# A change to a kernel

A Trainium2 kernel in raw Bass. Each change is traced through the code before it is run; then its result is given, and at the end why.

## The inputs

From the reference program:

~~~python
kernel_name = 'mk_cond_resid_d2_seqx_r4_99b236'
~~~

The reference program's inputs, by name, type and shape:

~~~text
x: float32 [32, 64, 1024]
itok_B_2_6: int32 [32]
condB_codebook: float32 [32]
L0_cond_W_gate: float32 [2752, 1024]
L0_cond_W_up: float32 [2752, 1024]
L0_cond_W_down: float32 [1024, 2752]
L0_cond_A_gate: float32 [1, 16, 16, 1024]
L0_cond_B_gate: float32 [1, 16, 2752, 16]
L0_cond_A_up: float32 [1, 16, 16, 1024]
L0_cond_B_up: float32 [1, 16, 2752, 16]
L0_cond_A_down: float32 [1, 16, 16, 2752]
L0_cond_B_down: float32 [1, 16, 1024, 16]
L1_cond_weight: float32 [1024, 1024]
L1_cond_scale_log: float32 [1024, 8, 1]
L1_cond_lora_A: float32 [64, 1024]
L1_cond_lora_B: float32 [1024, 64]
~~~

## The kernel

This version passes the check below. Parts that the changes do not touch are left out, as marked.

~~~python
import concourse.bass as bass
from concourse import mybir
from contextlib import ExitStack
F32 = mybir.dt.float32
F32R = mybir.dt.float32r
I32 = mybir.dt.int32
U8 = mybir.dt.uint8
ALU = mybir.AluOpType
ACT = mybir.ActivationFunctionType
AX = mybir.AxisListType
P = 128
BATCH, SEQ, H = 32, 64, 1024
F = 2752
RANK, NADAPT = 16, 16
LRANK = 64
NCODE = 32
TG = 512
NG = BATCH * SEQ // TG
BG = TG // SEQ
NPAIR = BG // 2
NB = 3
KT = H // P
NT = F // P
FREST = F - NT * P
FT = NT + 1
FC = 3
HT = H // P
HALF_TG = TG // 2
WARM = 11
EARLY = 6
UNIT = KT * P
# ... lines 32 to 37 stand in the diff
SLOTS = 4
LN_B = FT + HT
PIECES = [(256 * i, 256) for i in range(5)] + [(1280, 384), (1664, 384)]
QCOLS = sum(w for _, w in PIECES)
QW = max(w for _, w in PIECES)
NQ = len(PIECES) * NG
assert QCOLS * NG == KT * H and U_FFN % SLOTS == 0
NPIECE = len(PIECES)
BUFFERS = 2
MID = NCODE // 2
QSTEPS = 5 + 2 * (NCODE - 1) + 4
EXP_STEPS = 27
SETUP_STEPS = 4 + 10 + 2 * 5 + 1
HALF = float(0.5)
LOG2E = 1.4426950408889634
LN2_HI, LN2_LO = 0.693359375, -2.12194440e-4
EXP_POLY = [1.9875691500e-4, 1.3981999507e-3, 8.3334519073e-3, 4.1665795894e-2, 1.6666665459e-1,
            5.0000001201e-1]
ROUND = 12582912.0
def build(nc, x_in, idx_in, code_in, w_in, agu_in, bgu_in, ad_in, bd_in, qw_in, slog_in, qa_in, qb_in,
          mask_gu_in, out):
    ctx = ExitStack()
    with ctx:
        def sb(name, shape, dt=F32):
            return ctx.enter_context(nc.sbuf_tensor(name, shape, dt))
        def sem(name):
            return ctx.enter_context(nc.semaphore(name))
        def dram(name, shape):
            return nc.dram_tensor(name, shape, F32, kind="Internal").ap()
        agu_g = dram("agu_gathered", [NG, 2, P, 2, 4, KT * RANK])
# ... lines 68 to 77 left out
        w_hi = sb("w_hi", [P, SLOTS, UNIT], F32R)
        w_lo = sb("w_lo", [P, SLOTS, UNIT], F32R)
        w_raw = sb("w_raw", [P, 2, UNIT])
# ... lines 81 to 105 left out
        idx_f = x1[0:1, 0, TG - 2 * BATCH:TG].rearrange("p (a n) -> p a n", a=2)
        idx = sb("idx", [1, BATCH], I32)
        def f32(ap):
            return ap.bitcast(F32)
        w_first = gated[:, :, :].rearrange("p a n -> p (a n)")
        b_second = x_raw.rearrange("p a (b n) -> p (a b) n", n=2 * P)[:, 0:NB, :]
        HALVES = (slice(0, UNIT // 2), slice(UNIT // 2, UNIT))
        FIRST_PARTS = (slice(0, 1), slice(1, 2), slice(2, 4), slice(4, 6), slice(6, KT))
        e_all = x1[:, :, :].rearrange("p a n -> p (a n)").rearrange("p (b n) -> p b n", n=KT * H // P)
        e_scale, e_recip, sn, sr, sp_, s1, s2 = (e_all[:, i, :] for i in range(7))
        sx = e_scale
        def bank(name):
            return ctx.enter_context(nc.psum_tensor(name, [P, TG], F32))
        gate_ps = [bank("gate_ps0"), bank("gate_ps1")]
        up_ps = [bank("up_ps0"), bank("up_ps1")]
        t_wide = ctx.enter_context(nc.psum_tensor("t_wide", [P, 2 * TG], F32))
        t_ps = t_wide[:, 0:TG]
        out_ps = [t_wide[:, TG:2 * TG], bank("out_ps1")]
        td_ps = [t_ps, gate_ps[0]]
        code_ps = bank("code_ps")[:, 0:NCODE]
        idx_loaded, code_loaded, masks_loaded = sem("idx_loaded"), sem("code_loaded"), sem("masks_loaded")
        slog_loaded, scale_stored = sem("slog_loaded"), sem("scale_stored")
        a_gathered, b_gathered, d_gathered = sem("a_gathered"), sem("b_gathered"), sem("d_gathered")
        w_loaded = [sem("w_loaded0"), sem("w_loaded1")]
        x_loaded = [sem("x_loaded0"), sem("x_loaded1")]
        b_first_loaded = sem("b_first_loaded")
        w_first_loaded, a_first_rounded = sem("w_first_loaded"), sem("a_first_rounded")
        half_rounded, half_split = sem("half_rounded"), sem("half_split")
        zero_made, table_loaded, t_zeroed = sem("zero_made"), sem("table_loaded"), sem("t_zeroed")
        b_early_gathered, b_rest_gathered = sem("b_early_gathered"), sem("b_rest_gathered")
# ... lines 136 to 141 stand in the diff
        q_ab_rounded, q_ab_split = sem("q_ab_rounded"), sem("q_ab_split")
        x_first_loaded = [sem(f"x_first_loaded{i}") for i in range(len(FIRST_PARTS))]
        x1_loaded = sem("x1_loaded")
        exp_step = sem("exp_step")
        w_rounded, w_split = sem("w_rounded"), sem("w_split")
        x_rounded, x_split = sem("x_rounded"), sem("x_split")
        b_rounded, b_split = sem("b_rounded"), sem("b_split")
        silu_done, act_rounded = sem("silu_done"), sem("act_rounded")
        prod_done, act_split, evac_done = sem("prod_done"), sem("act_split"), sem("evac_done")
        t_masked_s, t_rounded_s, t_rest_s = sem("t_masked_s"), sem("t_rounded_s"), sem("t_rest_s")
        t_summed, t_lower = sem("t_summed"), sem("t_lower")
        t_hi_placed, t_lo_placed = sem("t_hi_placed"), sem("t_lo_placed")
        xsum_done = sem("xsum_done")
        x1_stored, x1_free = sem("x1_stored"), sem("x1_free")
        out_stored = [sem("out_stored0"), sem("out_stored1")]
        out_rest_stored = sem("out_rest_stored")
        unit_done, x_used, delta_done = sem("unit_done"), sem("x_used"), sem("delta_done")
        lora_done = sem("lora_done")
        q_step, weff_stored, piece_stored = sem("q_step"), sem("weff_stored"), sem("piece_stored")
        setup_step, idx_ready, scale_ready = sem("setup_step"), sem("idx_ready"), sem("scale_ready")
        def by_tile(w, slot):
            return w[:, slot, :].rearrange("p (k c) -> p k c", k=KT)
        def is_ad(at):
            return U_AD <= at < U_D
        NARROW = P // 2
        R0, R1, R2, R3 = (slice(32 * j, 32 * j + 32) for j in range(4))
        LEFT, RIGHT = slice(0, P), slice(P, 2 * P)
        B_LO_ROWS, B_LO_OF = slice(P // 2, P), slice(0, NB, 2)
        def lo_hi_place(t, pair):
            return t[R2 if pair % 2 == 0 else R3, 2 * (pair // 2), LEFT if pair % 2 == 0 else RIGHT]
# ... lines 172 to 175 left out
        def a_parts(c):
            for h, w in enumerate((w_hi, w_lo)):
                tiles = by_tile(w, c % SLOTS)
                hi, lo = tiles[:, :, 0:NARROW], tiles[:, :, NARROW:P]
                if is_ad(c):
                    raw = w_raw[:, c % 2, :].rearrange("p (h b k c) -> p h k b c", h=2, k=KT, c=RANK)[:, h, :, :, :]
                    yield hi.rearrange("p k (b c) -> p k b c", c=RANK), lo.rearrange("p k (b c) -> p k b c", c=RANK), raw
                else:
                    raw = w_raw[:, c % 2, :].rearrange("p (m h e k c) -> p h m k e c", m=2, h=2, k=KT, c=RANK)
                    for m in range(2):
                        rows = slice(2 * RANK * m, 2 * RANK * m + 2 * RANK)
                        yield (hi[:, :, rows].rearrange("p k (e c) -> p k e c", c=RANK),
                               lo[:, :, rows].rearrange("p k (e c) -> p k e c", c=RANK), raw[:, h, m, :, :, :])
        t_rest, t_lower_rows = gated[0:NARROW, 0, :], gated[0:NARROW, 1, :]
        def by_pair(t, s):
            return t[:, s * HALF_TG:(s + 1) * HALF_TG].rearrange("r (s n) -> r s n", s=2)
        def by_token(t, s, m):
            return t[0:NARROW, s * HALF_TG:(s + 1) * HALF_TG].rearrange("r (s m n) -> r s m n", s=2, n=SEQ)[:, :, m, :]
        def wide(row, s):
            return t_wide[row:row + NARROW, s * TG:(s + 1) * TG].rearrange("r (s w n) -> r s w n", s=2, w=2)
        def raw_by_tile(c, last):
            return w_raw[:, c % 2, :].rearrange("p (k c) -> p k c", k=KT)
        def loop(engine, end):
            return nc.Fori(0, end, engines=[engine.engine], hint_back_edge=True)
        block = ctx.enter_context(nc.Block())
        @block.sync
        def _(sp):
            def wait(semaphore, value):
                sp.wait_ge(semaphore, value)
                sp.nop(nofuse=True)
            def load_unit(c, half, src):
# ... lines 207 to 212 stand in the diff
                return ad_g[bass.ds(g, 1), s, :, :, :].rearrange("a p b n -> (a p) (b n)")
            def w_eff(o):
                return weff_d[:, :, o * P:(o + 1) * P]
            def load_x(m, j, src):
                wait(x_split, m - 1)
                sp.dma_start(x_raw[:, j % 2, :], src[:, j, :]).then_inc(x_loaded[j % 2], 16)
            def by_row(src, pairs):
                return src[:, :, pairs, :, :].rearrange("a t c r n -> r (a t c) n")
            def load_b(n, src, width):
                wait(b_split, n + 1)
                sp.dma_start(b_raw[R2, :, 0:width], by_row(src, slice(0, 3))).then_inc(b_loaded, 16)
                sp.dma_start(b_raw[R3, :, 0:width], by_row(src, slice(1, 4))).then_inc(b_loaded, 16)
                sp.dma_start(b_raw[R0, B_LO_OF, 0:width], by_row(src, slice(0, 4, 3))).then_inc(b_loaded, 16)
                sp.dma_start(b_raw[R1, B_LO_OF, 0:width], by_row(src, slice(0, 4, 3))).then_inc(b_loaded, 16)
                sp.dma_start(b_raw[0:64, 1, 0:width],
                             src[:, :, 1:3, :, :].rearrange("a t c r n -> (a t c r) n")).then_inc(b_loaded, 16)
            def adapter(g, b):
                return bass.ds(sp.value_load(idx[0:1, bass.ds(g * BG + b, 1)], min_val=0, max_val=NADAPT - 1), 1)
            def gather_a(g, s, b, one):
                sp.dma_start(agu_g[bass.ds(g, 1), bass.ds(s, 1), :, :, b, :].rearrange("a s p m n -> (a s p) m n"),
                             agu_in[one, :, :, :].rearrange("a p m n -> (a p) m n")).then_inc(a_gathered, 16)
            def gather_b(g, s, b, one, part=slice(0, FT), gathered=b_gathered):
                rows, pair = slice(b % 2 * RANK, b % 2 * RANK + RANK), bass.ds(s * 2 + b // 2, 1)
                sp.dma_start(bgu_g[bass.ds(g, 1), part, pair, rows, :].rearrange("a t c k n -> (a t) (c k) n"),
                             bgu_in[one, part, :, :].rearrange("a t k n -> (a t) k n")).then_inc(gathered, 16)
            def gather_d(g, s, b, one):
                rows, pair = slice(b % 2 * RANK, b % 2 * RANK + RANK), bass.ds(s * 2 + b // 2, 1)
                sp.dma_start(ad_g[bass.ds(g, 1), :, :, bass.ds(s * 4 + b, 1), :].rearrange("a t p b n -> (a t) p (b n)"),
                             ad_in[one, :, :, :].rearrange("a t p n -> (a t) p n")).then_inc(d_gathered, 16)
                sp.dma_start(bd_g[bass.ds(g, 1), :, pair, rows, :].rearrange("a t c k n -> (a t) (c k) n"),
                             bd_in[one, :, :, :].rearrange("a t k n -> (a t) k n")).then_inc(d_gathered, 16)
            sp.dma_start(idx_raw[:, :], idx_in).then_inc(idx_loaded, 16)
            for part, loaded in zip(FIRST_PARTS, x_first_loaded):
# ... lines 246 to 248 left out
                sp.dma_start(x_staged[:, part, :], x_in[0, :, part, :]).then_inc(loaded, 16)
            first += [adapter(0, b) for b in range(BG // 2, BG)]
            def load_a_first(s):
                c = U_A + s
                raw = w_raw[:, c % 2, :].rearrange("p (m b n) -> p m b n", m=2, b=BG // 2)
                wait(w_split, c - 1)
                for b in range(BG // 2):
                    sp.dma_start(raw[:, :, b, :],
                                 agu_in[first[s * (BG // 2) + b], :, :, :].rearrange("a p m n -> (a p) m n")).then_inc(w_loaded[c % 2], 16)
            load_a_first(0)
            load_a_first(1)
            def load_b_rows(raw, n, part, loaded):
                for b in part:
                    at = (R3 if b // 2 == 3 else R2).start + b % 2 * RANK
                    sp.dma_start(raw[at:at + RANK, min(b // 2, 2), :],
                                 bgu_in[first[b], n, :, :].rearrange("a r n -> (a r) n")).then_inc(loaded, 16)
            def copy_b(raw, copied):
                sp.dma_start(raw[R3, 0:2, :], raw[R2, 1:3, :]).then_inc(copied, 16)
                sp.dma_start(raw[R0, 0:2, :], raw[R2, 0:2, :]).then_inc(copied, 16)
                sp.dma_start(raw[R1, 0:2, :], raw[R2, 0:3:2, :]).then_inc(copied, 16)
            load_b_rows(b_raw, 0, range(BG), b_first_loaded)
            wait(x_split, 2)
            load_b_rows(b_second, 1, range(BG // 2), b_second_loaded)
            load_unit(5, 0, w_in[5 - U_P, :, :])
            wait(b_first_loaded, 16 * BG)
            copy_b(b_raw, b_loaded)
            load_b_rows(b_second, 1, range(BG // 2, BG), b_second_loaded)
            load_unit(6, 0, w_in[6 - U_P, :, :])
            wait(b_second_loaded, 16 * BG)
            copy_b(b_second, b_second_copied)
            for b in range(BG):
                if b == 1:
# ... lines 281 to 288 stand in the diff
                gather_b(0, b // 4, b % 4, first[b], slice(3, EARLY), b_early_gathered)
            def b_source(g, n):
                if n < FT:
                    return bgu_g[bass.ds(g, 1), n:n + 1, :, :, :]
                return bd_g[bass.ds(g, 1), n - FT:n - FT + 1, :, :, :]
            def ffn(g, last, first_group=False):
                half = g * (U_FFN // 2)
                def before(c):
                    if 41 <= c <= 5 + 2 * NT and c % 2 == 1:
                        q = (c - 5) // 2
                        load_b(g * LN_B + q, b_source(g, q), 2 * P)
                    if 52 <= c <= 73 and (c - 52) % 3 == 0:
                        n = FT + (c - 52) // 3
                        load_b(g * LN_B + n, b_source(g, n), P)
                    if 50 <= c <= 71 and (c - 50) % 3 == 0:
                        j = (c - 50) // 3
                        if last:
                            if j == 0:
                                wait(x1_stored, 16 * HT)
                            load_x((g + 1) * KT + j, j, x1_d[0, :, :, :])
                        else:
                            load_x((g + 1) * KT + j, j, x_in[bass.ds(g + 1, 1), :, :, :].rearrange("a p k n -> (a p) k n"))
                def unit(c):
# ... lines 312 to 317 stand in the diff
                        load_unit(c, half, w_in[c - U_P - FC, :, :])
                    elif last:
                        load_unit(c, half, w_eff(c - U_FFN))
                    elif c < U_FFN + U_A:
                        load_unit(c, half, w_in[c - U_FFN, :, :])
                    elif c < U_FFN + SLOTS:
                        load_unit(c, half, a_gu(g + 1, c - U_FFN - U_A))
                    else:
                        load_unit(c, half, w_in[c - U_FFN - U_P, :, :])
# ... lines 327 to 335 stand in the diff
                                wait(b_early_gathered, 16 * BG)
                            if first_group and i == 0 and k == 2 * (EARLY - 2):
                                wait(b_rest_gathered, 16 * BG)
                            load_b(g * LN_B + q,
                                   bgu_g[bass.ds(g, 1), bass.ds(q, 1), :, :, :], 2 * P)
                        if k % 4 == 1:
                            gather_d(g, i, k // 4, adapter(g, i * 4 + k // 4))
                        if k % 4 == 3 and not last:
                            one = adapter(g + 1, i * 4 + k // 4)
                            gather_a(g + 1, i, k // 4, one)
                            gather_b(g + 1, i, k // 4, one)
                        if first_group and i == 0 and k < BG:
                            gather_b(0, k // 4, k % 4, first[k], slice(EARLY, FT), b_rest_gathered)
                if first_group:
                    for i in range(2):
                        pairs(i)
                else:
                    with loop(sp, 2) as i:
                        pairs(i)
                wait(d_gathered, (g + 1) * (2 * 16 * BG))
                for c in range(40, U_FFN):
                    unit(c)
                if not last:
                    wait(a_gathered, (g + 1) * (16 * BG))
                for c in range(U_FFN, U_FFN + SLOTS):
                    if last:
                        wait_w_eff(c - U_FFN)
                    unit(c)
                if not last:
                    wait(b_gathered, (g + 1) * (16 * BG))
                    load_b((g + 1) * LN_B, b_source(g + 1, 0), 2 * P)
                    unit(U_FFN + 4)
                    unit(U_FFN + 5)
                    unit(U_FFN + 6)
                    load_b((g + 1) * LN_B + 1, b_source(g + 1, 1), 2 * P)
                    unit(U_FFN + 7)
# ... lines 372 to 374 left out
            def second(g, last):
                half = NG * (U_FFN // 2) + g * (HT // 2)
                def store(o, cols=slice(0, TG), extra=0, stored=None):
                    wait(evac_done, (NG + g) * HT + (o + 1 + BUFFERS + extra))
                    sp.dma_start(out[bass.ds(g, 1), o, :, cols].rearrange("a p n -> (a p) n"),
                                 x1[:, o % 2, cols]).then_inc(stored or out_stored[o % 2], 16)
                def load(c):
                    if c < HT:
                        wait_w_eff(c)
                    load_unit(c, half, w_eff(c % HT))
                load(SLOTS)
                load(SLOTS + 1)
# ... lines 387 to 390 left out
                for o in range(HT):
# ... lines 392 to 396 left out
                    c = SLOTS + 2 + o
                    if c < (HT if last else HT + SLOTS):
                        load(c)
                    if o < KT // 2 and not last:
                        part = slice(2 * o, 2 * o + 2)
                        sp.dma_start(x_staged[:, part, :],
                                     x1_d[bass.ds(g + 1, 1), :, part, :].rearrange("a p k n -> (a p) k n")).then_inc(x1_loaded, 16)
            ffn(0, False, True)
            with loop(sp, NG - 2) as g:
                ffn(g + 1, False)
            ffn(NG - 1, True)
            for credited in out_stored:
                sp.sem_inc(credited, 16)
            with loop(sp, NG - 1) as g:
# ... lines 411 to 416 left out
        def _(pool):
            def wait(semaphore, value):
                pool.wait_ge(semaphore, value)
                pool.nop(nofuse=True)
            def load_adapter(g, i, raw=q_b):
                at, width = PIECES[i]
                for rows in (slice(0, LRANK), slice(LRANK, 2 * LRANK)):
                    pool.dma_start(q_a[rows, :], qa_in[:, bass.ds(g * 8 + at // 256, 1), :].rearrange("r a n -> r (a n)")).then_inc(q_ab_loaded, 16)
# ... lines 425 to 482 left out
            def row(g, i, r):
                at, width = PIECES[i]
                return scale_row[r:r + 1, bass.ds(g * QCOLS + at, width)].to_broadcast([P, width])
            def load_piece(g, i):
                at, width = PIECES[i]
                pool.dma_start(q_w[:, 0:width], qw_in[:, bass.ds(g * QCOLS + at, width)]).then_inc(q_loaded, 16)
# ... lines 489 to 500 left out
                    wait(delta_done, n + 1)
                    load_adapter(*after)
                    wait(q_step, n * QSTEPS + (3 + QSTEPS))
                    load_piece(*after)
            def finish(g, last, i):
                n, (at, width) = g * NPIECE + i, PIECES[i]
                wait(q_step, n * QSTEPS + 2 * QSTEPS)
                if i + 1 < NPIECE:
                    load_scale(g, i + 1)
                elif not last:
                    load_scale(g + 1, 0)
                pool.dma_start(weff_flat[:, bass.ds(g * QCOLS + at, width)], q_out[:, 0:width]).then_inc(weff_stored, 16)
                wait(weff_stored, n * 16 + 16)
                pool.sem_inc(piece_stored, 1)
            def ffn(g, last):
                for i in range(5):
                    fetch_after(g, last, i)
                    finish(g, last, i)
                for i in range(5, NPIECE):
                    fetch_after(g, last, i)
                    for j in range((i - 5) * 4, (i - 5) * 4 + 4):
                        store_x1(g * HT + j, j, x1_d[bass.ds(g, 1), :, j, :].rearrange("a p n -> (a p) n"))
                    finish(g, last, i)
            wait(x_split, KT)
            load_piece(0, 0)
            load_scale(0, 0)
            with loop(pool, NG - 1) as g:
                ffn(g, False)
            ffn(NG - 1, True)
        @block.scalar
# ... lines 531 to 538 stand in the diff
                else:
                    done = copy(by_tile(w_hi, c % SLOTS), raw_by_tile(c, last))
                done.then_inc(w_rounded, 1)
            def round_x1(g, j):
                act.wait_ge(evac_done, (NG * HT + g * HT) + (j + 1 + BUFFERS))
                copy(x_hi[:, j, :], x_staged[:, j, :]).then_inc(x_rounded, 1)
            def round_b(n, width):
                act.wait_ge(b_loaded, 16 * (5 * n - 4))
                copy(b_stack[:, :, 0:width], b_raw[:, :, 0:width]).then_inc(b_rounded, 1)
            def round_ab(n, width, raw=q_b):
                act.wait_ge(q_ab_loaded, n * 64 + 64)
                copy(qa_stack[:, :], q_a[:, :]).then_inc(q_ab_rounded, 1)
                copy(qb_hi[:, 0:width], raw[:, 0:width]).then_inc(q_ab_rounded, 1)
            def lower_gu(g, s):
                act.wait_ge(unit_done, g * U_FFN + (U_A + s + 1))
                copy(by_pair(t_lower_rows, s), wide(NARROW, s)[:, :, 0, :]).then_inc(t_lower, 1)
            def round_gu(g, s):
                act.wait_ge(t_summed, 11 * g + 3 * s + 3)
                for m in range(2):
                    nc.scalar.activation(by_token(t_rounded, s, m), by_token(t_rest, s, m), ACT.Copy,
                                         scale=mask_gu[0:NARROW, BG // 2 + m:BG // 2 + m + 1]).then_inc(t_rounded_s, 1)
            def place_hi(g, s):
                act.wait_ge(t_rounded_s, 5 * g + 2 * s + 2)
                for m in range(2):
                    source = f32(by_pair(t_rounded[32 * m:32 * m + 32, :], s))
                    t = t_gu[:, m, :, :]
                    last = copy(t[R0, 0:2, LEFT] if s == 0 else t[R1, 1:3, RIGHT], source)
                    if s == 0 or m == 0:
                        for p in range(2):
                            last = copy(lo_hi_place(t, 2 * s + p), source[:, p, :])
                last.then_inc(t_hi_placed, 1)
            def place_d(g):
                for h in range(2):
                    copy(t_lower_rows[:, h * HALF_TG:(h + 1) * HALF_TG], td_ps[h][NARROW:P, 0:HALF_TG]).then_inc(t_lower, 1)
                act.wait_ge(t_masked_s, 3 * g + 3)
                copy(t_rounded[0:NARROW, :], t_masked[0:NARROW, :]).then_inc(t_rounded_s, 1)
                act.wait_ge(t_rounded_s, 5 * g + 5)
                halves = t_d[:, :, :].rearrange("r a n -> r (a n)").rearrange("r (a n) -> r a n", a=2)
                for p in range(2):
                    source = f32(t_rounded[32 * p:32 * p + 32, :].rearrange("r (s p n) -> r s p n", s=2, p=2)[:, :, p, :])
                    copy(t_d[(R2, R3)[p], B_LO_OF, (LEFT, RIGHT)[p]], source)
                    last = copy((halves[R1, :, 0:P], halves[R0, :, 2 * P:3 * P])[p], source)
                last.then_inc(t_hi_placed, 1)
            def silu_pair(q, k):
                act.wait_ge(act_split, q + 1)
                nc.scalar.activation(gated[:, k % 2, :], gate_ps[k % 2][:, :], ACT.Silu).then_inc(silu_done, 1)
            def round_act(q, k, dst):
                act.wait_ge(prod_done, q + 1 + BUFFERS)
                copy(dst, gated[:, k % 2:k % 2 + 1, :]).then_inc(act_rounded, 1)
            for c in (U_G0, U_UP0):
                act.dma_start(w_raw[:, c, :], w_in[c, :, :]).then_inc(w_loaded[c], 16)
            act.wait_ge(zero_made, 1)
            nc.scalar.activation(amax[:, :], amax[:, :], ACT.Silu).then_inc(table_loaded, 1)
            for part, loaded in zip(FIRST_PARTS, x_first_loaded):
                act.wait_ge(loaded, 16)
                for j in range(part.start, part.stop):
                    copy(x_hi[:, j, :], x_staged[:, j, :]).then_inc(x_rounded, 1)
                if part.start < 2:
                    act.wait_ge(w_loaded[part.start], 16)
                    for half in HALVES:
                        copy(w_hi[:, part.start, half], w_raw[:, part.start, half]).then_inc(half_rounded, 1)
                if part.start == 4:
                    act.dma_start(w_first, w_in[4 - U_P, :, :]).then_inc(w_first_loaded, 16)
            for c in (U_A, U_A + 1):
                act.wait_ge(w_loaded[c % 2], 16 * (1 + BG // 2))
                for hi, _, raw in a_parts(c):
                    copy(hi, raw).then_inc(a_first_rounded, 1)
# ... lines 606 to 612 stand in the diff
                if first:
                    act.wait_ge(w_first_loaded, 16)
                    copy(w_hi[:, 0, :], w_first).then_inc(w_rounded, 5)
                    act.wait_ge(w_split, 5)
                else:
                    round_unit(4, half)
                    round_b(g * LN_B, 2 * P)
                    done(U_UP0)
                    round_unit(5, half)
                lower_gu(g, 0)
                round_gu(g, 0)
                lower_gu(g, 1)
                if first:
                    act.wait_ge(t_zeroed, 1)
                place_hi(g, 0)
                round_gu(g, 1)
                if first:
                    act.wait_ge(b_loaded, 16 * 3)
                    act.wait_ge(b_first_last_copied, 16 * 2)
                    copy(b_stack[:, :, :], b_raw[:, :, :]).then_inc(b_rounded, 1)
                place_hi(g, 1)
                if first:
                    round_unit(5, half)
                round_unit(6, half)
                act.wait_ge(lora_done, g * FT + 1)
                if first:
                    act.wait_ge(b_second_copied, 16 * 3)
                    act.wait_ge(b_second_last_copied, 16 * 2)
                    copy(b_stack[:, :, :], b_second).then_inc(b_rounded, 1)
                else:
                    round_b(g * LN_B + 1, 2 * P)
                silu_pair(g * FT, 0)
# ... lines 645 to 651 stand in the diff
                    act.wait_ge(lora_done, g * FT + q + 1)
                def begin_piece(n, width):
                    act.wait_ge(setup_step, SETUP_STEPS)
                    act.wait_ge(delta_done, n + 1)
                    act.wait_ge(q_step, n * QSTEPS + QSTEPS)
                    nc.scalar.activation(q_delta[:, 0:width], t_ps[:, 0:width], ACT.Copy, scale=HALF)
                    copy(q_acc2[:, 0:width], code[:, MID:MID + 1].to_broadcast([P, width]))
                    copy(q_acc[:, 0:width], code[:, 0:1].to_broadcast([P, width])).then_inc(q_begun, 1)
                def pairs(i, at, b_first=(), ahead=False):
                    if ahead:
                        paired(1)
                        act.wait_ge(b_third_last_copied, 16 * 2)
                        round_b(2, 2 * P)
                        silu_pair(1, 1)
                    for k in range(8):
# ... lines 667 to 673 stand in the diff
                            q = i * 4 + (1 + k // 2)
                            if not ahead or k > 1:
                                paired(q)
# ... lines 677 to 683 stand in the diff
                            round_act(g * FT + q, 1 + k // 2, act_hi[:, bass.ds(q, 1), :])
                        if k == 4:
                            round_ab(g * NPIECE + i + 1, PIECES[at + 1][1])
                if first:
                    pairs(0, 0, (3,), True)
                    with loop(act, 3) as i:
                        pairs(i + 1, 0)
                else:
                    with loop(act, 4) as i:
                        pairs(i, 0)
                pairs(4, 4, (7,))
                done(44)
                round_unit(48, half)
                paired(NT)
                act.wait_ge(act_split, g * FT + NT + 1)
                nc.scalar.activation(gated[FREST:P, 1, :], gate_ps[1][0:FREST, :], ACT.Silu).then_inc(silu_done, 1)
                act.wait_ge(prod_done, g * FT + FT + BUFFERS)
                copy(act_hi[0:FREST, NT, :], gated[0:FREST, 1, :]).then_inc(act_rounded, 1)
                for v in (45, 46):
                    done(v)
                    round_unit(v + 4, half)
                done(47)
# ... lines 706 to 712 stand in the diff
                            j = it * 4 + k // 3
                            act.wait_ge(x_loaded[(k // 3) % 2], 16 * (g * 4 + it * 2 + (k // 3 // 2 + 1)))
                            act.wait_ge(xsum_done, g * HT + (j + 1))
                            copy(x_hi[:, slice(j, j + 1), :], x_raw[:, (k // 3) % 2:(k // 3) % 2 + 1, :]).then_inc(x_rounded, 1)
                        act.wait_ge(unit_done, base + it * 12 + (U_D + 1 + k))
                        if k % 3 == 0:
                            round_b(g * LN_B + it * 4 + (FT + k // 3), P)
                        round_unit(52 + it * 12 + k, half, last)
# ... lines 721 to 727 stand in the diff
                        for k in range(KT - 1):
                            act.wait_ge(x_used, g * (KT - 1) + (k + 1))
                            round_x1(g, k)
                    act.wait_ge(unit_done, base + (v + 1))
                    if v == HT - 1 and not last:
                        round_x1(g, v)
                    if v < HT - SLOTS or not last:
                        round_unit(SLOTS + v, half, True)
            opening(0, True)
            gate_up(0, True)
            with loop(act, NG - 1) as g:
                down(g, False)
                opening(g + 1)
                gate_up(g + 1)
            down(NG - 1, True)
            with loop(act, NG - 1) as g:
                second(g, False)
            second(NG - 1, True)
        @block.vector
        def _(dve):
            def step(n, ins):
                ins.then_inc(setup_step, 1)
                dve.wait_ge(setup_step, n)
            nc.vector.memset(amax[:, :], 0.0)
            nc.vector.memset(f32(t_rounded[:, :]), 0.0).then_inc(zero_made, 1)
            for credited in (prod_done, act_split, evac_done):
                dve.sem_inc(credited, BUFFERS)
            dve.sem_inc(b_split, 1)
            dve.sem_inc(q_step, QSTEPS)
            dve.wait_ge(idx_loaded, 16)
# ... lines 758 to 763 left out
            def split_unit(c, u, last=False):
                dve.wait_ge(w_rounded, u + 1)
                if not last and (is_ad(c) or is_a(c % U_FFN)):
                    for hi, lo, raw in a_parts(c):
                        done = nc.vector.tensor_tensor(lo, raw, f32(hi), ALU.subtract)
                else:
                    done = nc.vector.tensor_tensor(by_tile(w_lo, c % SLOTS), raw_by_tile(c, last),
                                                   f32(by_tile(w_hi, c % SLOTS)), ALU.subtract)
                done.then_inc(w_split, 1)
            def split_x(m, j, at, staged=False):
                dve.wait_ge(x_rounded, m + 1)
                src = x_staged[:, j:j + 1, :] if staged else x_raw[:, j % 2:j % 2 + 1, :]
                nc.vector.tensor_tensor(x_lo[:, at, :], src, f32(x_hi[:, at, :]),
# ... lines 777 to 810 left out
            for j in range(KT):
                split_x(j, j, slice(j, j + 1), staged=True)
                if j < 2:
                    for n, half in enumerate(HALVES):
                        dve.wait_ge(half_rounded, 2 * j + n + 1)
                        nc.vector.tensor_tensor(w_lo[:, j, half], w_raw[:, j, half], f32(w_hi[:, j, half]),
                                                ALU.subtract).then_inc(w_split if n else half_split, 1)
            halves = 0
            for c in (U_A, U_A + 1):
# ... lines 820 to 823 left out
                last.then_inc(w_split, 1)
# ... lines 825 to 908 left out
            def join_gu(g, s):
                dve.wait_ge(unit_done, g * U_FFN + (U_A + s + 1))
# ... lines 911 to 978 left out
            def opening(g, first=False):
                base = g * U_FFN
                def done(v):
                    dve.wait_ge(unit_done, base + (v + 1))
                done(U_G0)
                if first:
                    dve.wait_ge(w_rounded, 5)
                    nc.vector.tensor_tensor(w_lo[:, 0, :], w_first, f32(w_hi[:, 0, :]), ALU.subtract).then_inc(w_split, 1)
# ... lines 987 to 1016 left out
            def gate_up(g, first=False):
                base = g * U_FFN
                def done(v):
                    dve.wait_ge(unit_done, base + (v + 1))
                def pairs(i, at, b_first=(), ahead=False):
# ... lines 1022 to 1025 left out
                    for k in range(8):
# ... lines 1027 to 1029 left out
                        if k % 2 == 1:
# ... lines 1031 to 1035 left out
                            elif not ahead or k > 1:
                                product(g * FT + q, 1 + k // 2)
                                split_b(g * LN_B + q + 1, 2 * P)
                            split_act(g * FT + q, 1 + k // 2, bass.ds(q, 1))
                        if not at:
                            share(steps, k, 8)
                        elif k < 6:
# ... lines 1043 to 1060 left out
                for v in (45, 46):
                    done(v)
                    split_unit(v + 4, base + v + 4)
                done(47)
                place_d(g)
                split_unit(51, base + 51)
            def down(g, last):
                base = g * U_FFN
# ... lines 1069 to 1085 left out
            def second(g, last):
                base = NG * U_FFN + g * HT
                m = (NG + 1) * KT + g * KT
                for v in range(HT):
# ... lines 1090 to 1105 left out
                    if v < HT - SLOTS or not last:
                        split_unit(SLOTS + v, base + SLOTS + v, True)
# ... lines 1108 to 1118 left out
        def _(pe):
# ... lines 1120 to 1124 left out
            def unit(slot, out_ap, moving, start=True, stop=False, tiles=KT, wait=None, mark=None):
                for k in range(tiles):
# ... lines 1127 to 1131 left out
                    last = three(out_ap, w_hi[0:n, slot, cols], w_lo[0:n, slot, cols], m_hi, m_lo,
# ... lines 1133 to 1136 left out
            def stacked(out_ap, slot, k, stop=False):
                cols = slice(k * P, (k + 1) * P)
                mm(out_ap, w_hi[:, slot, cols], act_hi[:, NT, :], start=False, stop=False)
# ... lines 1140 to 1153 left out
            def gate(base, c, q, k):
                pe.wait_ge(w_split, base + c + 1)
                pe.wait_ge(prod_done, q + 1)
                unit(c % SLOTS, gate_ps[k % 2][:, :], x_moving).then_inc(unit_done, 1)
            def up(base, c, k):
                pe.wait_ge(w_split, base + c + 1)
                unit(c % SLOTS, up_ps[k % 2][:, :], x_moving).then_inc(unit_done, 1)
# ... lines 1161 to 1164 left out
            def first_units():
                gate0, up0 = (U_G0, gate_ps[0]), (U_UP0, up_ps[0])
                def piece(c, out_ap, at, n):
# ... lines 1168 to 1170 left out
                    for k, cols in tiles:
                        pe.wait_ge(x_rounded, k + 1)
                        mm(out_ap[:, :], w_hi[:, c, cols], x_hi[:, k, :], start=k == 0, stop=False)
                    if early:
                        pe.wait_ge(half_split, c + 1)
                    else:
                        pe.wait_ge(w_split, c + 1)
                    for k, cols in tiles:
                        mm(out_ap[:, :], w_lo[:, c, cols], x_hi[:, k, :], start=False, stop=False)
                    for k, cols in tiles:
                        pe.wait_ge(x_split, k + 1)
                        last = mm(out_ap[:, :], w_hi[:, c, cols], x_lo[:, k, :], start=False, stop=False)
# ... lines 1183 to 1191 left out
            def next_units(g):
                base = g * U_FFN
                pe.wait_ge(w_split, base + (U_G0 + 1))
                pe.wait_ge(prod_done, g * FT + 1)
                unit(U_G0 % SLOTS, gate_ps[0][:, :], x_moving,
                     wait=lambda k: pe.wait_ge(x_split, g * KT + (k + 1))).then_inc(unit_done, 1)
                up(base, U_UP0, 0)
            def ffn(g, last_group):
                base = g * U_FFN
                pe.wait_ge(evac_done, g * HT + 1)
                for s in range(2):
                    pe.wait_ge(w_split, base + (U_A + s + 1))
                    for h, w in enumerate((w_hi, w_lo)):
# ... lines 1205 to 1229 left out
                for s in range(FC):
                    c = U_AD + s
                    pe.wait_ge(w_split, base + c + 1)
                    for k in range(min(KT, FT - s * KT)):
# ... lines 1234 to 1236 left out
                        for h, w in enumerate((w_hi, w_lo)):
                            cols = slice(h * HALF_TG, (h + 1) * HALF_TG)
                            if t < NT:
                                last = mm(td_ps[h][:, :], w[:, c % SLOTS, tile], act_both[:, t:t + FT + 1:FT, cols],
                                          start=t == 0, stop=False)
                            else:
                                last = mm(td_ps[h][:, 0:HALF_TG], w[:, c % SLOTS, tile], act_hi[:, NT, cols],
                                          start=False, stop=True)
                    last.then_inc(unit_done, 1)
                with loop(pe, 2) as it:
                    for k in range(12):
# ... lines 1248 to 1251 left out
                        pe.wait_ge(w_split, base + it * 12 + (c + 1))
                        if s == 0:
                            pe.wait_ge(evac_done, n + 1)
                        last = unit(c % SLOTS, out_ps[jj % 2][:, :], lambda k: act_moving(s * KT + k), start=s == 0,
                                    tiles=min(KT, NT - s * KT))
                        if s == 2:
                            last = stacked(out_ps[jj % 2][:, :], c % SLOTS, NT - s * KT)
# ... lines 1259 to 1268 left out
            def second(g, last):
                base = NG * U_FFN + g * HT
                for o in range(HT):
                    pe.wait_ge(w_split, base + o + 1)
                    pe.wait_ge(evac_done, g * HT + (NG * HT + o + 1))
                    def wait(k):
                        pe.wait_ge(x_split, NG * KT + g * KT + (k + 1))
# ... lines 1276 to 1278 left out
                    if last and o == HT - 1:
                        for h in range(2):
                            cols = slice(h * HALF_TG, (h + 1) * HALF_TG)
                            unit(o % SLOTS, (out_ps[o % 2], gate_ps[0])[h][:, cols], lambda k: (x_hi[:, k, cols], x_lo[:, k, cols]),
                                 stop=True).then_inc(unit_done, 1)
                    else:
                        unit(o % SLOTS, out_ps[o % 2][:, :], x_moving, stop=True, wait=wait if o == 0 else None,
# ... lines 1286 to 1296 left out
def kernel(**inputs):
# ... lines 1298 to 1310 left out
    whole = NT * P
    FP = FC * KT * P
    gate, up = tiles(w_gate[:whole], KT, NT), tiles(w_up[:whole], KT, NT)
# ... lines 1314 to 1331 left out
    arrays = {
# ... lines 1333 to 1335 left out
        "w_in": units,
# ... lines 1337 to 1355 left out
~~~

## The check

Each version is built for the chip and then run in the instruction-level simulator with its race detector on. The run must end, and the outputs must be finite and agree with the reference within bounds. A version can fail by a data race, a semaphore race, a deadlock, NaN or inf, wrong values, a read of memory that it has not written, or a refusal by the build. The simulator fills memory that was never written with NaN and refuses most reads of bytes that still belong to an earlier tile. The race detector takes semaphore waits and drains, with what follows from them, as order. Queue order serves between TensorE's matmuls and transposes, except in the row-tile case below; on another engine it does not order a compute instruction's write after an earlier compute instruction's read, whatever the distance. It also counts as data races, when nothing orders them, two engines on one PSUM bank and 32-partition quadrant, reads included; two matmuls from different row tiles of one tiling mode into one bank and quadrant; and two Pool instructions in which different Q7 cores both read or both write the same 16 partitions, the cores being counted from each operand's start partition. A wait on an engine's compute instruction covers its earlier compute instructions. Most reads of SBUF or PSUM bytes last written under another tensor's name are refused, padding included.

## Change 1, to the kernel above

~~~diff
--- before.py
+++ after.py
@@ -32,6 +32,7 @@
 U_G0, U_UP0, U_A, U_P = 0, 1, 2, 2
 U_M = U_P + 2 * NT
 MORE_LOADS = BG // 2 - 1
+F_PAIRS = 20
 U_AD = U_M + 1
 U_D = U_AD + FC
 U_FFN = U_D + FC * HT
@@ -136,6 +137,7 @@
         b_third_loaded, b_third_last_copied = sem("b_third_loaded"), sem("b_third_last_copied")
         b_second_loaded, b_second_copied = sem("b_second_loaded"), sem("b_second_copied")
         b_first_last_copied, b_second_last_copied = sem("b_first_last_copied"), sem("b_second_last_copied")
+        pair_loaded = sem("pair_loaded")
         b_loaded, q_loaded, q_ab_loaded = sem("b_loaded"), sem("q_loaded"), sem("q_ab_loaded")
         q_scale_loaded = sem("q_scale_loaded")
         q_begun = sem("q_begun")
@@ -207,6 +209,9 @@
                 if half is not None:
                     wait(w_split, half * 2 + (c - 1))
                 sp.dma_start(w_raw[:, c % 2, :], src).then_inc(w_loaded[c % 2], 16)
+            def load_two(c, half, src):
+                wait(w_split, half * 2 + c)
+                sp.dma_start(w_raw[:, 0:2, :], src.rearrange("a p n -> p a n")).then_inc(pair_loaded, 16)
             def a_gu(g, s):
                 return agu_g[bass.ds(g, 1), s, :, :, :, :].rearrange("a p m b n -> (a p) (m b n)")
             def a_d(g, s):
@@ -281,8 +286,6 @@
                     wait(b_split, 2)
                     load_b_rows(b_raw, 2, range(BG), b_third_loaded)
                     load_unit(7, 0, w_in[7 - U_P, :, :])
-                if b == 3:
-                    load_unit(8, 0, w_in[8 - U_P, :, :])
                 if b == 5:
                     wait(b_third_loaded, 16 * BG)
                     copy_b(b_raw, b_loaded)
@@ -312,6 +315,9 @@
                     before(c)
                     if U_AD <= c < U_D:
                         load_unit(c, half, a_d(g, c - U_AD))
+                    elif c < 8 + 2 * F_PAIRS:
+                        if c % 2 == 0:
+                            load_two(c, half, w_in[c - U_P:c - U_P + 2, :, :])
                     elif c < U_D:
                         load_unit(c, half, w_in[c - U_P, :, :])
                     elif c < U_FFN:
@@ -327,9 +333,8 @@
                 def pairs(i):
                     for k in range(16):
                         done = first_group and i == 0 and k == 0
-                        if not done:
-                            load_unit(8 + k, half + i * 8,
-                                      w_in[bass.ds(i * 16 + (8 + k - U_P), 1), :, :].rearrange("a p n -> (a p) n"))
+                        if k % 2 == 0:
+                            load_two(8 + k, half + i * 8, w_in[bass.ds(i * 16 + (8 + k - U_P), 2), :, :])
                         if k % 2 == 0 and not done:
                             q = i * 8 + (2 + k // 2)
                             if first_group and i == 0 and k == 2:
@@ -531,8 +536,12 @@
         def _(act):
             def copy(dst, src):
                 return nc.scalar.activation(dst, src, ACT.Copy)
+            def round_two(c, pairs_before, k):
+                act.wait_ge(pair_loaded, 16 * (pairs_before + (k // 2 + 1)))
+                copy(by_tile(w_hi, c % SLOTS), raw_by_tile(c, False)).then_inc(w_rounded, 1)
             def round_unit(c, half, last=False):
-                act.wait_ge(w_loaded[c % 2], 16 * (half + (c // 2 + 1 + MORE_LOADS - (c % 2 == 0))))
+                less = F_PAIRS if c >= 8 + 2 * F_PAIRS and not last else 0
+                act.wait_ge(w_loaded[c % 2], 16 * (half + (c // 2 + 1 + MORE_LOADS - less - (c % 2 == 0))))
                 if not last and (is_ad(c) or is_a(c % U_FFN)):
                     for hi, _, raw in a_parts(c):
                         done = copy(hi, raw)
@@ -606,7 +615,7 @@
                 if c == U_A:
                     round_ab(0, PIECES[0][1], q_b_first)
             def opening(g, first=False):
-                base, half = g * U_FFN, g * (U_FFN // 2)
+                base, half = g * U_FFN, g * (U_FFN // 2 - F_PAIRS)
                 def done(v):
                     act.wait_ge(unit_done, base + (v + 1))
                 done(U_G0)
@@ -645,7 +654,7 @@
                 round_act(g * FT, 0, act_hi[:, 0:1, :])
                 round_unit(7, half)
             def gate_up(g, first=False):
-                base, half = g * U_FFN, g * (U_FFN // 2)
+                base, half = g * U_FFN, g * (U_FFN // 2 - F_PAIRS)
                 def done(v):
                     act.wait_ge(unit_done, base + (v + 1))
                 def paired(q):
@@ -667,7 +676,7 @@
                         late = k in b_first
                         act.wait_ge(unit_done, base + i * 8 + (5 + k))
                         if not late:
-                            round_unit(8 + at * 8 + k, half + (i - at) * 4)
+                            round_two(8 + at * 8 + k, g * F_PAIRS + i * 4, k)
                         if k == 0:
                             begin_piece(g * NPIECE + i, 256)
                         if k % 2 == 1:
@@ -677,7 +686,7 @@
                             if late:
                                 round_b(g * LN_B + q + 1, 2 * P)
                                 silu_pair(g * FT + q, 1 + k // 2)
-                                round_unit(8 + at * 8 + k, half + (i - at) * 4)
+                                round_two(8 + at * 8 + k, g * F_PAIRS + i * 4, k)
                             elif not ahead or k > 1:
                                 silu_pair(g * FT + q, 1 + k // 2)
                                 round_b(g * LN_B + q + 1, 2 * P)
@@ -706,7 +715,7 @@
                 place_d(g)
                 round_unit(51, half)
             def down(g, last):
-                base, half = g * U_FFN, g * (U_FFN // 2)
+                base, half = g * U_FFN, g * (U_FFN // 2 - F_PAIRS) - (F_PAIRS if last else 0)
                 for it in range(2):
                     for k in range(12):
                         if k % 3 == 2:
@@ -721,7 +730,7 @@
                         if k == 7 and not (last and it):
                             round_ab(g * NPIECE + it + 6, PIECES[(it + 6) % NPIECE][1])
             def second(g, last):
-                base, half = NG * U_FFN + g * HT, NG * (U_FFN // 2) + g * (HT // 2)
+                base, half = NG * U_FFN + g * HT, NG * (U_FFN // 2 - F_PAIRS) + g * (HT // 2)
                 for v in range(HT):
                     if v == HT - 1 and not last:
                         act.wait_ge(x1_loaded, g * (16 * KT // 2) + 16 * KT // 2)
~~~

### Trace

1. Hunks in order.
 - `F_PAIRS = 20`: a new constant.
 - `pair_loaded`: a new semaphore.
 - `load_two`: one SP DMA fills both `w_raw` slots after `w_split` reaches `half*2 + c`.
 - The early `load_unit(8, ...)` under `b == 3` is removed.
 - `unit(c)` gets a branch `c < 8 + 2 * F_PAIRS`.
 - SP `pairs` issues `load_two` on even k, now also at k = 0 of the first group.
 - ACT gains `round_two`, and `round_unit` counts `less`.
 - `opening`, `gate_up`, `down` and `second` get a `half` lowered by `F_PAIRS` per group.
 - ACT `pairs` calls `round_two` in both its normal and late places.

2. Constants. NT = 2752 // 128 = 21, FT = 22, and `U_M = U_P + 2 * NT` = 44. Then U_AD = 45, U_D = 48 and U_FFN = 48 + 24 = 72. The gate and up units through the weights run from 4 to 43, unit 44 is the merged remainder (`w_in[42]`), 45 to 47 are the down adapters, and 48 onward read `w_in[c - 5]`, so 48 reads `w_in[43]`. The new limit is `8 + 2 * F_PAIRS` = 48, which lies beyond U_M and beyond U_AD.

3. `load_two` as a DMA. `src.rearrange("a p n -> p a n")` gives [128, 2, 1024], which matches `w_raw[:, 0:2, :]`. Both sides are fp32, the partition stays in dim 0 of the SBUF side, and the last dim is contiguous. The dynamic slice `bass.ds(i*16 + (8+k-U_P), 2)` starts at 6 for i = 0, k = 0 and reaches 36..37 for i = 1, k = 14, inside `w_in`. Nothing is illegal here.

4. Does `load_two(8)` overwrite a slot still in use? Group 0 has half = 0, so it waits for `w_split` >= 8: units 0 to 7 are split. Slot 0 last held 6 and slot 1 last held 7. DVE splits follow the ACT rounds through `w_rounded`, so both readers are done. Closed by `wait(w_split, half * 2 + c)`. The removed early load took a wait for 7 with it; the new wait is stronger.

5. Middle trip, i = 1, k = 4 on SP: c = 12, half + 8, so the wait is 16 + 12 = 28 and the unit is 28. ACT counterpart: i = 2, k = 4 gives unit 8 + 16 + 4 = 28, waiting `pair_loaded` >= 16 * (8 + 3) = 176. Pairs 8, 10, ..., 28 number 11. The count agrees. One semaphore for all pairs is safe so far, since pair n+1 is issued only after the splits of pair n, which follow its full landing.

6. The last stretch on SP: `for c in range(40, U_FFN): unit(c)`. Here c = 40 and 42 are ordinary pairs, the 17th and 18th. At c = 44 the test `U_AD <= c < U_D` is false and 44 < 48, so `load_two(44, half, w_in[42:44])` runs. It waits `w_split` >= 44 and writes unit 44 to slot 0 and `w_in[43]`, a down weight, to slot 1.

7. Then c = 45. `before(45)` calls `load_b` with q = 20, which waits `b_split` >= 21. The semaphore starts with one credit, so 20 splits are needed, n = 0..19. n = 19 is split as q + 1 with q = 18, which is i = 4, k = 3 in DVE `pairs`; that code does not reach unit 44. The adapter branch then calls `load_unit(45, half, a_d(...))`, whose wait is `half * 2 + (c - 1)` = 44. This is the same value that `load_two(44)` waited for.

8. Does any line hold unit 45's DMA until the pair's DMA has landed in slot 1? `load_unit(45)` writes `w_raw[:, 1, :]`; `load_two(44)` writes `w_raw[:, 0:2, :]`. Between them stand only `w_split` >= 44 and `b_split` >= 21, neither of which depends on `pair_loaded` reaching 19 * 16. SP itself never waits on `pair_loaded`. The Trainium skill's DMA page says that two DMAs through the same engine and queue are not ordered, and that only the full completion count gives order. So two writes of slot 1 are unordered.

9. The ACT side at the same spot. `pairs(4, 4, (7,))` has at = 4, so its units are 40 + k for k = 0..7, namely 40 to 47. At k = 5, `round_two(45, g * F_PAIRS + 16, 5)` waits 16 * (16 + 3) = 304 in group 0, satisfied by the pair at 44, and reads `w_raw[:, 1, :]`. The adapter's load signals `w_loaded[1]`, which `round_two` does not wait on. The read is unordered with that DMA's write as well: a second race on the same slot.

10. Also at units 45 to 47, `round_two` copies by tile, while `split_unit` takes `a_parts(c)` because `is_ad(c)` holds. The hi halves would be laid out wrongly, which alone would spoil values.

11. At k = 6, `round_two(46, ...)` waits 16 * (16 + 4) = 320. Group 0 issues 8 + 8 pairs in `pairs` and then 40, 42, 44: 19 in all, 304. Unit 46 takes the adapter branch. The next `load_two` is group 1's unit 8, waiting `w_split` >= 72 + 8 = 80. That needs unit 46 split, which needs ACT past this wait. SP sticks at `load_unit(47)`, waiting for 46 splits. This is a certain hang, but it comes after steps 8 and 9 in program and run order.

12. Remaining `half` adjustments. `less` is 20 per parity, yet the even side loses loads 8..44 (19) and the odd side loses 9..43 (18). Those counts are wrong past unit 47, but the run does not get there.

13. Weighing. The unordered writes into slot 1 at units 44 and 45 exist on every schedule, and ACT's unguarded read of slot 1 at unit 45 follows. The hang at ACT's wait for 320 is equally certain but is met later. A detector that checks accesses as they occur should report the race first; the rival forecast is the deadlock.

Verdict before the run: it fails with a data race (chance of passing: 2 in 100).

### Result

The version failed with a data race.

~~~text
RaceCondition: Single-core race (core 0)
WRITE(w_raw) without proper synchronization with prior op WRITE(w_raw) that updates pair_loaded to 304, but this WRITE only waited on pair_loaded >= 288. Both are SDMA packets (numbered per (queue, engine) ring, over the whole run, in the order their producers registered them): prior is packets on HWDGE queue of SP (qSPDynamicHW) engines 0,1,2,3,4,5,6,7,8,9,10,11,12,13,14,15 (#201 on engine 0); current is packets on HWDGE queue of SP (qSPDynamicHW) engines 0,1,2,3,4,5,6,7,8,9,10,11,12,13,14,15 (#207 on engine 0): same ring (engine 0), but no packet from #201 up to (not including) #207 carries  [cut]
Prior Instruction I-889 :  SP DMACopy out=[dt.float32@w_raw_set:[[2048, 128], [1024, 2], [1, 1024]]] in=[dt.float32@w_in_set+5505024:[[1024, 128], [131072, 2], [1, 1024]]] queue=qSPDynamicHW mode=Copy oob_is_err=True cce_op=AluOpType.bypass single_packet=False ant_dge_precooked=True  update:S[pair_loaded]+=16
Current Instruction I-899 :  SP DMACopy out=[dt.float32@w_raw_set+1024:[[2048, 128], [1, 1024]]] in=[dt.float32@ad_gathered_set:[[1024, 128], [1, 1024]]] queue=qSPDynamicHW mode=Copy oob_is_err=True cce_op=AluOpType.bypass single_packet=False ant_dge_precooked=True  update:S[w_loaded1]+=16
~~~

## Trying a fix

Steps 6 to 10 found it: I-889 is `load_two(44)` raising `pair_loaded` to 304, I-899 the adapter load of unit 45, covered only to 288. `F_PAIRS = 20` reaches past the 18 true pairs, 8 to 43. A repair must lower it and send units 44 to 47 through `round_unit` in both places.

~~~diff
--- before.py
+++ after.py
@@ -33,5 +33,5 @@
 U_M = U_P + 2 * NT
 MORE_LOADS = BG // 2 - 1
-F_PAIRS = 20
+F_PAIRS = 18
 U_AD = U_M + 1
 U_D = U_AD + FC
@@ -660,4 +660,9 @@
                 def paired(q):
                     act.wait_ge(lora_done, g * FT + q + 1)
+                def round_next(i, at, k):
+                    if at * 8 + k < 2 * F_PAIRS:
+                        round_two(8 + at * 8 + k, g * F_PAIRS + i * 4, k)
+                    else:
+                        round_unit(8 + at * 8 + k, half + (i - at) * 4)
                 def begin_piece(n, width):
                     act.wait_ge(setup_step, SETUP_STEPS)
@@ -677,5 +682,5 @@
                         act.wait_ge(unit_done, base + i * 8 + (5 + k))
                         if not late:
-                            round_two(8 + at * 8 + k, g * F_PAIRS + i * 4, k)
+                            round_next(i, at, k)
                         if k == 0:
                             begin_piece(g * NPIECE + i, 256)
@@ -687,5 +692,5 @@
                                 round_b(g * LN_B + q + 1, 2 * P)
                                 silu_pair(g * FT + q, 1 + k // 2)
-                                round_two(8 + at * 8 + k, g * F_PAIRS + i * 4, k)
+                                round_next(i, at, k)
                             elif not ahead or k > 1:
                                 silu_pair(g * FT + q, 1 + k // 2)
~~~

Unit 44 and the adapters again load singly behind `w_split`, and ACT waits on `w_loaded` for them. Each parity loses exactly 18 loads per group: unit 72 then needs 21 even loads and unit 73 needs 22 odd ones, which a recount confirms. The 18 pairs match `round_two` in every group. The remaining risk is a deadlock or count error in later groups, which the first race hid; the recount makes it small. Chance of passing: 90 in 100.

The patched version passed the check.

The check passes with the pairs ending at unit 43, so the race on slot 1 is gone and the later counts hold in all groups; the patched version was not run on a chip. The patch cures the fault and keeps all 18 true pairs; of the units below the old limit of 48 and from 8 up, only 44 to 47 load singly. `round_next` was not run apart from the new limit, so neither part is proven alone. The printed code shows no other place to mend.

## Why change 1 failed

Within one ring a later DMA's write is not ordered after an earlier DMA's write, and nothing is ordered across engines. The Trainium skill's DMA page gives the full count of the completion semaphore as the order that a kernel author has.

Before the change, `load_unit(c)` waited for `w_split` >= c - 1 in group 0. That covers unit c - 2, the last unit in the same slot, whose split follows its landing. A pair's DMA at unit 44 also fills the slot that unit 45 writes next, so the same wait no longer covers the last writer. A chip would be harmed too, since the weight tile may land over the adapter.

The trace in hindsight. The forecast was right, and step 8 decided it.

Step 11 has one false step: "SP sticks at `load_unit(47)`, waiting for 46 splits". Forty-six splits cover units 0 to 45, which do not need unit 46; SP would stick at `load_unit(48)`, waiting for 47. The hang at 320 itself recounts, but was not run.

Steps 7 and 10 lean on DVE lines that are left out. The message settles the doubt of step 7, since only 288 was known. The ACT read of step 9 and the layout of step 10 were not reported by the run; the patched version has neither, nor the hang, because `round_next` uses `round_unit` from unit 44.

To carry over. When loads are merged into pairs that fill both halves of a buffer, check the last pair against the unit that follows it: see whether the pair's second half is what its reader expects there. A later DMA into either half needs a wait that covers the pair's landing.
